# A change to a kernel

A Trainium2 kernel in Tile. Each change is traced through the code before it is run; then its result is given, and at the end why.

## The inputs

From the reference program:

~~~python
kernel_name = 'mk_seq_postln_d2_jaxref_r4_1926a8'
~~~

The reference program's inputs, by name, type and shape:

~~~text
L0_attn_x: float32 [4, 1024, 256]
L0_attn_conv_weight: float32 [256, 1, 4]
L0_attn_conv_bias: float32 [256]
L0_attn_Wr_w: float32 [256, 256]
L0_attn_Wr_b: float32 [256]
L0_attn_Wi_w: float32 [256, 256]
L0_attn_Wi_b: float32 [256]
L0_attn_log_a: float32 [256]
L0_attn_out_w: float32 [256, 256]
L0_attn_norm_w: float32 [256]
L0_ffn_W1: float32 [256, 1024]
L0_ffn_b1: float32 [1024]
L0_ffn_W2: float32 [1024, 256]
L0_ffn_b2: float32 [256]
L1_attn_in_proj_w: float32 [512, 256]
L1_attn_conv_w: float32 [256, 1, 4]
L1_attn_conv_b: float32 [256]
L1_attn_x_proj_w: float32 [33, 256]
L1_attn_dt_proj_w: float32 [256, 1]
L1_attn_dt_proj_b: float32 [256]
L1_attn_A_log: float32 [256, 16]
L1_attn_out_proj_w: float32 [256, 256]
L1_ffn_w1: float32 [256, 1024]
L1_ffn_b1: float32 [1024]
L1_ffn_w2: float32 [1024, 256]
L1_ffn_b2: float32 [256]
~~~

## The kernel

This version passes the check below. Lines that stand in the diff are not repeated here, as marked.

~~~python
from contextlib import ExitStack
import concourse.bass as bass
import concourse.tile as tile
from concourse import mybir
from concourse.masks import make_identity
from concourse._compat import with_exitstack
F32 = mybir.dt.float32
F32R = mybir.dt.float32r
AF = mybir.ActivationFunctionType
ALU = mybir.AluOpType
P = 128
D = 256
T = 512
NS = 4
INTER = 1024
# ... lines 16 to 21 stand in the diff
    tc: tile.TileContext,
    x: bass.AP,
    conv0_w: bass.AP,
    conv0_b: bass.AP,
    wrT: bass.AP,
    wr_b: bass.AP,
    wiT: bass.AP,
    wi_b: bass.AP,
    log_a: bass.AP,
    out_wT: bass.AP,
    norm_w: bass.AP,
    f0_w1: bass.AP,
    f0_b1: bass.AP,
    f0_w2: bass.AP,
    f0_b2: bass.AP,
    in_projT: bass.AP,
    conv1_w: bass.AP,
    conv1_b: bass.AP,
    x_projT: bass.AP,
    dt_w: bass.AP,
    dt_b: bass.AP,
    a_log: bass.AP,
    out_projT: bass.AP,
    f1_w1: bass.AP,
    f1_b1: bass.AP,
    f1_w2: bass.AP,
    f1_b2: bass.AP,
    out: bass.AP,
# ... lines 50 to 71 stand in the diff
    G.memset(mhalf, -0.5)
    lnhalf = ctile([P, 1], "lnhalf")
# ... lines 74 to 118 stand in the diff
    V.tensor_scalar(sp3, sp, 0.25, 1.0 / 3.0, op0=ALU.mult, op1=ALU.add)
    V.tensor_tensor(sp3, sp3, sp, ALU.mult)
    V.scalar_tensor_tensor(sp3, sp3, 0.5, sp, op0=ALU.add, op1=ALU.mult)
    V.scalar_tensor_tensor(sp3, sp3, 1.0, sp, op0=ALU.add, op1=ALU.mult)
    V.tensor_tensor(sp3, sp3, sp2, ALU.subtract)
    V.tensor_scalar(near, la, 4.0, None, op0=ALU.is_gt)
    V.tensor_tensor(sp3, sp3, near, ALU.mult)
    V.tensor_tensor(sp2, sp2, sp3, ALU.add)
    V.tensor_scalar(rate, sp2, -8.0, -1e-30, op0=ALU.mult, op1=ALU.min)
# ... lines 128 to 205 stand in the diff
        for a, b in ((0, 0), (0, 1), (1, 0)):
# ... lines 207 to 423 stand in the diff
        for n in range(NST):
# ... lines 425 to 448 stand in the diff
                        V.tensor_scalar(acc[:, s, :], pt[:, q, :], ct[:, s, n : n + 1], None, op0=ALU.mult)
# ... lines 450 to 534 stand in the diff
    import numpy as np
    g = {k: np.asarray(v) for k, v in inputs.items()}
    xp = g["L1_attn_x_proj_w"]
    nst = (xp.shape[0] - 1) // 2
    xp = np.concatenate([xp[2 * nst :], xp[: 2 * nst]], axis=0)
    return [
        ("x", g["L0_attn_x"]),
        ("conv0_w", g["L0_attn_conv_weight"][:, 0, :]),
        ("conv0_b", g["L0_attn_conv_bias"]),
        ("wrT", g["L0_attn_Wr_w"].T),
        ("wr_b", g["L0_attn_Wr_b"]),
        ("wiT", g["L0_attn_Wi_w"].T),
        ("wi_b", g["L0_attn_Wi_b"]),
        ("log_a", g["L0_attn_log_a"]),
        ("out_wT", g["L0_attn_out_w"].T),
        ("norm_w", g["L0_attn_norm_w"]),
        ("f0_w1", g["L0_ffn_W1"]),
        ("f0_b1", g["L0_ffn_b1"]),
        ("f0_w2", g["L0_ffn_W2"]),
        ("f0_b2", g["L0_ffn_b2"]),
        ("in_projT", g["L1_attn_in_proj_w"].T),
        ("conv1_w", g["L1_attn_conv_w"][:, 0, :]),
        ("conv1_b", g["L1_attn_conv_b"]),
        ("x_projT", xp.T),
        ("dt_w", g["L1_attn_dt_proj_w"][:, 0]),
        ("dt_b", g["L1_attn_dt_proj_b"]),
        ("a_log", g["L1_attn_A_log"]),
        ("out_projT", g["L1_attn_out_proj_w"].T),
        ("f1_w1", g["L1_ffn_w1"]),
        ("f1_b1", g["L1_ffn_b1"]),
        ("f1_w2", g["L1_ffn_w2"]),
        ("f1_b2", g["L1_ffn_b2"]),
    ]
def kernel(**inputs):
    import numpy as _np
    import concourse.bacc as _bacc
    import concourse.tile as _tile
    from concourse import mybir as _mybir
    from concourse.bass_utils import run_bass_kernel_spmd as _run
    nc = _bacc.Bacc("TRN2", target_bir_lowering=False, num_devices=1)
    arrays, args = {}, []
    for name, a in _layout(inputs):
        a = _np.ascontiguousarray(a)
        arrays[f"in_{name}_dram"] = a
        args.append(nc.dram_tensor(f"in_{name}_dram", a.shape, _mybir.dt.from_np(a.dtype), kind="ExternalInput").ap())
# ... lines 580 to 586 stand in the diff
~~~

## The check

Each version is built for the chip and then run in the instruction-level simulator with its race detector on. The run must end, and the outputs must be finite and agree with the reference within bounds. A version can fail by a data race, a semaphore race, a deadlock, NaN or inf, wrong values, a read of memory that it has not written, or a refusal by the build. The simulator fills memory that was never written with NaN and refuses most reads of bytes that still belong to an earlier tile. Tile gives a tile its slot at its first write; tiles of one tag take their slots in the order in which the code first writes them, while other ready work may be reordered; a deadlock over slots is found when the kernel is built.

## Change 1, to the kernel above

~~~diff
--- before.py
+++ after.py
@@ -16,6 +16,10 @@
 NI = INTER // P
 NST = 16
 LE_SET = "natural_log_exp_and_others"
+FIRST = [256, 512, 256]
+LAST = [512, 256, 256]
+HBUFS = 8
+CONV = [0, 0]
 @with_exitstack
 def kernel_body(
     ctx: ExitStack,
@@ -50,22 +54,38 @@
 ):
     nc = tc.nc
     NB, L, _ = x.shape
-    NHALF = L // T
-    NBLK = NB * NHALF
     cp = ctx.enter_context(tc.tile_pool(name="const", bufs=1))
     wk = ctx.enter_context(tc.tile_pool(name="work", bufs=2))
     ps = ctx.enter_context(tc.tile_pool(name="psum", bufs=2, space=bass.MemoryType.PSUM))
     dr = ctx.enter_context(tc.tile_pool(name="dram", bufs=2, space=bass.MemoryType.DRAM))
     V, S, G, TE = nc.vector, nc.scalar, nc.gpsimd, nc.tensor
+    blocks = []
+    for b in range(NB):
+        cuts = [T] * (L // T)
+        if b == 0:
+            cuts = FIRST
+        elif b == NB - 1:
+            cuts = LAST
+        t0 = 0
+        for n in cuts:
+            blocks.append((b, t0, n))
+            t0 += n
+    NBLK = len(blocks)
     def ctile(shape, name, dt=F32):
         return cp.tile(shape, dt, tag=name, name=name)
     uid = [0]
     def wtile(shape, tag, bufs, dt=F32):
         uid[0] += 1
         return wk.tile(shape, dt, tag=tag, name=f"{tag}_{uid[0]}", bufs=bufs)
-    def ptile(shape, tag="mm", bufs=4):
+    def ptile(shape, tag, bufs=2):
         uid[0] += 1
         return ps.tile(shape, F32, tag=tag, name=f"{tag}_{uid[0]}", bufs=bufs)
+    def load_x(k):
+        b, t0, n = blocks[k]
+        xn = wtile([P, NS, D], "xn", 1)
+        nc.sync.dma_start(xn[:, : n // P, :], x[b, t0 : t0 + n, :].rearrange("(s p) d -> p s d", p=P))
+        return xn
+    xn_first = load_x(0)
     ident = ctile([P, P], "ident")
     make_identity(nc, ident)
     mhalf = ctile([P, NS], "mhalf")
@@ -74,45 +94,47 @@
     G.memset(lnhalf, -0.6931471805599453)
     tiny = ctile([P, 1], "tiny")
     G.memset(tiny, 1e-18)
-    def load_vec(src, name, n=2):
+    def load_vec(src, name, n=2, q=None):
         t = ctile([P, n], name)
-        nc.sync.dma_start(t, src.rearrange("(c p) -> p c", p=P))
+        (q or nc.sync).dma_start(t, src.rearrange("(c p) -> p c", p=P))
         return t
-    def load_mat(src, name, eng=None):
+    def load_mat(src, name, q=None):
         k, m = src.shape
         t = ctile([P, k // P, m], name)
-        (eng or nc.sync).dma_start(t, src.rearrange("(c p) m -> p c m", p=P))
+        (q or nc.sync).dma_start(t, src.rearrange("(c p) m -> p c m", p=P))
         return t
+    la = load_vec(log_a, "la", q=nc.scalar)
     c0w = ctile([P, 2, 4], "c0w")
     nc.sync.dma_start(c0w, conv0_w.rearrange("(c p) k -> p c k", p=P))
     c0b = load_vec(conv0_b, "c0b")
-    la = load_vec(log_a, "la")
+    wr_sb = load_mat(wrT, "wr_sb", q=nc.scalar)
     rb = load_vec(wr_b, "rb")
     ib = load_vec(wi_b, "ib")
-    wr_sb = load_mat(wrT, "wr_sb")
     wi_sb = load_mat(wiT, "wi_sb")
     ow_sb = load_mat(out_wT, "ow_sb")
     nw = ctile([P, D], "nw")
     nc.sync.dma_start(nw, norm_w.partition_broadcast(P))
     V.tensor_scalar(rb, rb, 0.5, None, op0=ALU.mult)
     V.tensor_scalar(ib, ib, 0.5, None, op0=ALU.mult)
+    def ln_group():
+        return tc.keep_in_program_order(S.preload_act_table_set(LE_SET))
     sp = ctile([P, 2], "sp")
     sp2 = ctile([P, 2], "sp2")
     sp3 = ctile([P, 2], "sp3")
+    near = ctile([P, 2], "near")
     rate = ctile([P, 2], "rate")
     rate_h = ctile([P, 2], "rate_h")
     clip_r = ctile([P, 2], "clip_r")
     clip_s = ctile([P, 2], "clip_s")
+    S.preload_act_table_set(LE_SET)
     S.activation(sp, la, AF.Abs)
     S.activation(sp, sp, AF.Exp, scale=-1.0)
-    S.preload_act_table_set(LE_SET)
     S.activation(sp2, sp, AF.Ln, bias=1.0)
     V.tensor_scalar(sp3, sp, 1.0, -1.0, op0=ALU.add, op1=ALU.add)
     V.tensor_tensor(sp3, sp, sp3, ALU.subtract)
     V.tensor_tensor(sp2, sp2, sp3, ALU.add)
     V.tensor_scalar(sp3, la, -1.0, 0.0, op0=ALU.mult, op1=ALU.max)
     V.tensor_tensor(sp2, sp2, sp3, ALU.add)
-    near = ctile([P, 2], "near")
     V.tensor_scalar(near, sp, 1.0, None, op0=ALU.add)
     V.reciprocal(sp, near)
     V.tensor_scalar(sp, sp, -1.0, 1.0, op0=ALU.mult, op1=ALU.add)
@@ -128,78 +150,90 @@
     V.tensor_scalar(rate_h, rate, 0.5, None, op0=ALU.mult)
     V.tensor_scalar(sp3, rate, -1.0, None, op0=ALU.mult)
     V.reciprocal(sp2, sp3)
-    V.tensor_scalar(clip_r, sp2, 32.23619130191664, None, op0=ALU.mult)
+    V.tensor_scalar(clip_r, sp2, 32.23619130191664, -1.0, op0=ALU.mult, op1=ALU.add)
     V.tensor_scalar(clip_s, sp2, 160.0, None, op0=ALU.mult)
-    def split(src, name, tag):
+    def split(src, name, eng):
         k, m = src.shape
-        kc = k // P
-        hi = ctile([P, kc, m], name + "h", F32R)
-        lo = ctile([P, kc, m], name + "l", F32R)
-        for c in range(kc):
-            st = wtile([P, NI, T], "hid", 1)
-            st = st.rearrange("p a b -> p (a b)")[:, :m]
-            nc.sync.dma_start(st, src[c * P : (c + 1) * P, :])
-            G.tensor_copy(hi[:, c, :], st)
-            V.tensor_tensor(lo[:, c, :], st, hi[:, c, :].bitcast(F32), ALU.subtract)
+        hi = ctile([P, k // P, m], name + "h", F32R)
+        lo = ctile([P, k // P, m], name + "l", F32R)
+        for c in range(k // P):
+            for at in range(0, m, T):
+                st = wtile([P, T], "hid", HBUFS)
+                nc.sync.dma_start(st, src[c * P : (c + 1) * P, at : at + T])
+                h, l = hi[:, c, at : at + T], lo[:, c, at : at + T]
+                (eng.copy if eng is S else eng.tensor_copy)(h, st)
+                V.tensor_tensor(l, st, h.bitcast(F32), ALU.subtract)
         return hi, lo
+    ones = ctile([33, P], "ones", F32R)
     def bias_rows(src, name):
-        st = ctile([1, D], name + "s")
-        nc.sync.dma_start(st, src.rearrange("(o d) -> o d", o=1))
-        return st
-    W1 = [None, None]
-    W2 = [None, None]
-    B1 = [None, None]
-    B2 = [None, None]
-    def load_ffn(i, w1, b1, w2, b2):
-        W1[i] = split(w1, f"w1_{i}", "st")
-        B1[i] = load_vec(b1, f"b1_{i}", NI)
-        W2[i] = load_mat(w2, f"w2_{i}")
-        t = ctile([P, D], f"b2_{i}")
-        nc.sync.dma_start(t, b2.partition_broadcast(P))
-        B2[i] = t
-    load_ffn(0, f0_w1, f0_b1, f0_w2, f0_b2)
-    ip_hi, ip_lo = split(in_projT, "ip", "st")
-    c1w = ctile([P, 2, 4], "c1w")
-    nc.sync.dma_start(c1w, conv1_w.rearrange("(c p) k -> p c k", p=P))
-    c1b = load_vec(conv1_b, "c1b")
-    xp_w = load_mat(x_projT, "xp_w")
-    V.tensor_scalar(xp_w, xp_w, 0.5, None, op0=ALU.mult)
-    dtw = load_vec(dt_w, "dtw")
-    dtb = load_vec(dt_b, "dtb")
-    a_sb = ctile([P, 2, NST], "a_sb")
-    nc.sync.dma_start(a_sb, a_log.rearrange("(c p) n -> p c n", p=P))
-    S.activation(a_sb, a_sb, AF.Exp)
-    V.tensor_scalar(a_sb, a_sb, -1.0, None, op0=ALU.mult)
-    op_sb = load_mat(out_projT, "op_sb")
-    load_ffn(1, f1_w1, f1_b1, f1_w2, f1_b2)
+        t = ctile([33, D], name, F32R)
+        st = wtile([P, T], "c_t", 2)
+        hi = wtile([P, T], "c_e", 2, F32R)
+        G.memset(st[:33, 0:D], 0.0)
+        V.tensor_copy(t, st[:33, 0:D])
+        nc.sync.dma_start(st[0:1, 0:D], src.rearrange("(o d) -> o d", o=1))
+        nc.sync.dma_start(st[32:33, 0:D], src.rearrange("(o d) -> o d", o=1))
+        V.tensor_copy(t[0:1, :], st[0:1, 0:D])
+        V.tensor_copy(hi[32:33, 0:D], st[32:33, 0:D])
+        V.tensor_tensor(t[32:33, :], st[32:33, 0:D], hi[32:33, 0:D].bitcast(F32), ALU.subtract)
+        return t
+    W1, B1, W2, B2 = [None, None], [None, None], [None, None], [None, None]
+    IP, xp_w, dtw, dtb, a_sb, c1w, c1b, op_sb = ([None] for _ in range(8))
+    def weights_1():
+        W1[0] = split(f0_w1, "w1_0", S)
+        B1[0] = load_vec(f0_b1, "b1_0", NI)
+        W2[0] = load_mat(f0_w2, "w2_0", q=nc.scalar)
+        fill = wtile([P, T], "dtB", 1)
+        G.memset(fill[:33, :P], 1.0)
+        V.tensor_copy(ones, fill[:33, :P])
+        B2[0] = bias_rows(f0_b2, "b2_0")
+        IP[0] = split(in_projT, "ip", G)
+        c1w[0] = ctile([P, 2, 4], "c1w")
+        nc.sync.dma_start(c1w[0], conv1_w.rearrange("(c p) k -> p c k", p=P))
+        c1b[0] = load_vec(conv1_b, "c1b")
+        xp_w[0] = load_mat(x_projT, "xp_w")
+        V.tensor_scalar(xp_w[0], xp_w[0], 0.5, None, op0=ALU.mult)
+        dtw[0] = load_vec(dt_w, "dtw")
+        dtb[0] = load_vec(dt_b, "dtb")
+        a_sb[0] = ctile([P, 2, NST], "a_sb")
+        nc.sync.dma_start(a_sb[0], a_log.rearrange("(c p) n -> p c n", p=P))
+        S.activation(a_sb[0], a_sb[0], AF.Exp)
+        V.tensor_scalar(a_sb[0], a_sb[0], -1.0, None, op0=ALU.mult)
+    def weights_2():
+        op_sb[0] = load_mat(out_projT, "op_sb")
+        W1[1] = split(f1_w1, "w1_1", G)
+        B1[1] = load_vec(f1_b1, "b1_1", NI)
+        W2[1] = load_mat(f1_w2, "w2_1")
+        B2[1] = bias_rows(f1_b2, "b2_1")
     state = ctile([P, 2, NST], "state")
     carry_h = ctile([P, 2], "carry_h")
     carry_s = ctile([P, 2], "carry_s")
     halo0 = ctile([P, 2, 3], "halo0")
     halo1 = ctile([P, 2, 3], "halo1")
-    def layernorm_stats(v, mv, s):
-        st = wtile([P, 6], "bnst", 4)
+    def layernorm_stats(v, mv, s, mm):
+        st = wtile([P, 6], "bnst" + mm, 4)
         V.bn_stats(st, v[:, s, :])
         V.bn_aggr(mv[:, s, :], st)
-    def layernorm_fin(v, mv, dst):
-        nm = wtile([P, NS], "nm", 3)
-        rs = wtile([P, NS], "rs", 3)
-        G.tensor_scalar(nm, mv[:, :, 0], -1.0, None, op0=ALU.mult)
-        G.tensor_scalar(rs, mv[:, :, 1], 1e-5, None, op0=ALU.add)
-        G.tensor_tensor(rs, rs, mhalf, ALU.pow)
-        for s in range(NS):
-            G.tensor_scalar(dst[:, s, :], v[:, s, :], nm[:, s : s + 1], rs[:, s : s + 1],
-                            op0=ALU.add, op1=ALU.mult)
-    def transpose_split(src):
+    def layernorm_fin(v, mv, dst, ns, mm):
+        nm = wtile([P, NS], "nm" + mm, 2)
+        rs = wtile([P, NS], "rs" + mm, 2)
+        G.tensor_scalar(nm[:, :ns], mv[:, :ns, 0], -1.0, None, op0=ALU.mult)
+        G.tensor_scalar(rs[:, :ns], mv[:, :ns, 1], 1e-5, None, op0=ALU.add)
+        G.tensor_tensor(rs[:, :ns], rs[:, :ns], mhalf[:, :ns], ALU.pow)
+        G.tensor_tensor(nm[:, :ns], nm[:, :ns], rs[:, :ns], ALU.mult)
+        for s in range(ns):
+            S.activation(dst[:, s, :], v[:, s, :], AF.Identity, scale=rs[:, s : s + 1], bias=nm[:, s : s + 1])
+    def transpose_split(src, ns, mm):
         hi = wtile([P, 2, T], "th", 1, F32R)
         lo = wtile([P, 2, T], "tl", 1, F32R)
-        for c in range(2):
-            pt = ptile([P, T])
-            for s in range(NS):
+        n = ns * P
+        for c in range(2):
+            pt = ptile([P, T], mm)
+            for s in range(ns):
                 TE.transpose(pt[:, s * P : (s + 1) * P], src[:, s, c * P : (c + 1) * P], ident)
-            S.copy(hi[:, c, :], pt)
-            V.tensor_tensor(lo[:, c, :], pt, hi[:, c, :].bitcast(F32), ALU.subtract)
-            yield
+            S.copy(hi[:, c, :n], pt[:, :n])
+            V.tensor_tensor(lo[:, c, :n], pt[:, :n], hi[:, c, :n].bitcast(F32), ALU.subtract)
+            yield 1.2
         return hi, lo
     def mm3(dst, lhs, rhs, lsl, rsl, kc=2):
         n = 0
@@ -207,217 +241,234 @@
             for c in range(kc):
                 TE.matmul(dst, lhs[a][:, c, lsl], rhs[b][:, c, rsl], start=(n == 0), stop=(n == 3 * kc - 1))
                 n += 1
-    def ffn(i, src):
-        xt = yield from transpose_split(src)
-        hid = wtile([P, NI, T], "hid", 1)
+    def ffn(i, src, ns, mm):
+        n = ns * P
+        xt = yield from transpose_split(src, ns, mm)
+        hid = []
         for f in range(NI):
-            ph = ptile([P, T])
-            mm3(ph, W1[i], xt, slice(f * P, (f + 1) * P), slice(0, T))
-            S.activation(hid[:, f, :], ph, AF.Relu, bias=B1[i][:, f : f + 1])
-            yield
-        v = wtile([P, NS, D], "v", 2)
-        mv = wtile([P, NS, 2], "mv", 3)
-        G.tensor_tensor(v, src, B2[i].rearrange("p (o d) -> p o d", o=1).to_broadcast([P, NS, D]), ALU.add)
-        for s2 in range(NS // 2):
-            po = ptile([P, 2, D])
+            ph = ptile([P, T], mm)
+            mm3(ph[:, :n], W1[i], xt, slice(f * P, (f + 1) * P), slice(0, n))
+            h = wtile([P, T], "hid", HBUFS)
+            S.activation(h[:, :n], ph[:, :n], AF.Relu, bias=B1[i][:, f : f + 1])
+            hid.append(h)
+            yield 1.3
+        mv = wtile([P, NS, 2], "mv" + mm, 3)
+        pos = []
+        for s2 in range(ns // 2):
+            po = ptile([P, 2, D], mm)
+            TE.matmul(po, ones, B2[i].rearrange("p (o d) -> p o d", o=1).to_broadcast([33, 2, D]),
+                      start=True, stop=False)
+            pos.append(po)
+        for f in range(NI):
+            for s in range(ns):
+                TE.matmul(pos[s // 2][:, s % 2, :], hid[f][:, s * P : (s + 1) * P], W2[i][:, f, :],
+                          start=False, stop=(s % 2 == 1 and f == NI - 1))
+            yield 0.43 * ns
+        for s2 in range(ns // 2):
+            sl = src[:, 2 * s2 : 2 * s2 + 2, :]
+            V.tensor_tensor(sl, pos[s2], sl, ALU.add)
             for q in range(2):
-                s = 2 * s2 + q
-                for f in range(NI):
-                    TE.matmul(po[:, q, :], hid[:, f, s * P : (s + 1) * P], W2[i][:, f, :],
-                              start=(f == 0), stop=(f == NI - 1))
-                yield
-            V.tensor_tensor(v[:, 2 * s2 : 2 * s2 + 2, :], po, v[:, 2 * s2 : 2 * s2 + 2, :], ALU.add)
-            for q in range(2):
-                layernorm_stats(v, mv, 2 * s2 + q)
-            yield
-        return v, mv
-    def stage_a(k):
-        b, half = divmod(k, NHALF)
-        xn = wtile([P, NS, D], "xn", 1)
-        nc.sync.dma_start(xn, x[b, half * T : (half + 1) * T, :].rearrange("(s p) d -> p s d", p=P))
+                layernorm_stats(src, mv, 2 * s2 + q, mm)
+            yield 1.4
+        return src, mv
+    def conv(dst, src, w, bias, n, mode, tag):
+        if mode == 0:
+            V.tensor_scalar(dst, src[:, 0:n], w[:, 0:1], bias, op0=ALU.mult, op1=ALU.add)
+        else:
+            S.activation(dst, src[:, 0:n], AF.Identity, scale=w[:, 0:1], bias=bias)
+        for t in range(1, 4):
+            if t < mode:
+                p = wtile([P, T], tag, 2)[:, :n]
+                if t == 1 or mode == 5:
+                    G.tensor_scalar(p, src[:, t : t + n], w[:, t : t + 1], 0.0, op0=ALU.mult, op1=ALU.add)
+                else:
+                    S.activation(p, src[:, t : t + n], AF.Copy, scale=w[:, t : t + 1])
+                G.tensor_tensor(dst, dst, p, ALU.add)
+            else:
+                V.scalar_tensor_tensor(dst, src[:, t : t + n], w[:, t : t + 1], dst, op0=ALU.mult, op1=ALU.add)
+    def with_halo(tag, src, halo, c, n, first, last):
+        t = wtile([P, T + 3], f"{tag}{c}", 1)
+        if first:
+            G.memset(t[:, 0:3], 0.0)
+        else:
+            G.tensor_copy(t[:, 0:3], halo[:, c, :])
+        S.copy(t[:, 3 : n + 3], src)
+        if not last:
+            G.tensor_copy(halo[:, c, :], t[:, n : n + 3])
+        return t
+    def stage_a(k, xn=None):
+        mm = "mm2"
+        b, t0, n = blocks[k]
+        ns, first, last = n // P, t0 == 0, t0 + n == L
+        if xn is None:
+            xn = load_x(k)
         xcs = []
         for c in range(2):
-            pt = ptile([P, T])
-            for s in range(NS):
+            pt = ptile([P, T], mm)
+            for s in range(ns):
                 TE.transpose(pt[:, s * P : (s + 1) * P], xn[:, s, c * P : (c + 1) * P], ident)
-            xt = wtile([P, T + 3], f"xt{c}", 1)
-            if half == 0:
-                G.memset(xt[:, 0:3], 0.0)
-            else:
-                G.tensor_copy(xt[:, 0:3], halo0[:, c, :])
-            S.copy(xt[:, 3 : T + 3], pt)
-            if half < NHALF - 1:
-                G.tensor_copy(halo0[:, c, :], xt[:, T : T + 3])
-            xc = wtile([P, T], f"xc{c}", 1)
-            V.tensor_scalar(xc, xt[:, 0:T], c0w[:, c, 0:1], c0b[:, c : c + 1], op0=ALU.mult, op1=ALU.add)
-            for t in range(1, 4):
-                V.scalar_tensor_tensor(xc, xt[:, t : t + T], c0w[:, c, t : t + 1], xc, op0=ALU.mult, op1=ALU.add)
+            xt = with_halo("xt", pt[:, :n], halo0, c, n, first, last)
+            xc = wtile([P, T], f"xc{c}", 1)[:, :n]
+            conv(xc, xt, c0w[:, c, :], c0b[:, c : c + 1], n, CONV[0], "a_e")
             xcs.append(xc)
-            yield
+            yield 2.1
         rr, ee, tis = [], [], []
         for c in range(2):
-            pr = ptile([P, T])
-            for ci in range(2):
-                TE.matmul(pr, wr_sb[:, ci, c * P : (c + 1) * P], xcs[ci], start=(ci == 0), stop=(ci == 1))
-            thr = wtile([P, T], "a_thr", 2)
-            S.activation(thr, pr, AF.Tanh, scale=0.5, bias=rb[:, c : c + 1])
-            rr.append(thr)
-            yield
-            pi = ptile([P, T])
-            for ci in range(2):
-                TE.matmul(pi, wi_sb[:, ci, c * P : (c + 1) * P], xcs[ci], start=(ci == 0), stop=(ci == 1))
-            thi = wtile([P, T], "a_thi", 2)
-            S.activation(thi, pi, AF.Tanh, scale=0.5, bias=ib[:, c : c + 1])
-            tis.append(thi)
-            yield
-        for c in range(2):
-            e = wtile([P, T], "a_e", 2)
+            for w, bias, tag, lst in ((wr_sb, rb, "a_thr", rr), (wi_sb, ib, "a_thi", tis)):
+                pr = ptile([P, T], mm)[:, :n]
+                for ci in range(2):
+                    TE.matmul(pr, w[:, ci, c * P : (c + 1) * P], xcs[ci], start=(ci == 0), stop=(ci == 1))
+                th = wtile([P, T + 1], tag, 2)[:, :n]
+                S.activation(th, pr, AF.Tanh, scale=0.5, bias=bias[:, c : c + 1])
+                lst.append(th)
+                yield 1.7
+        for c in range(2):
+            e = wtile([P, T], "a_e", 2)[:, :n]
             S.activation(e, rr[c], AF.Exp, scale=rate[:, c : c + 1], bias=rate[:, c : c + 1])
             S.activation(e, e, AF.Relu, scale=-1.0, bias=1.0)
-            G.tensor_scalar(rr[c], rr[c], 1.0, clip_r[:, c : c + 1], op0=ALU.add, op1=ALU.min)
+            V.tensor_scalar(rr[c], rr[c], clip_r[:, c : c + 1], 1.0, op0=ALU.min, op1=ALU.add)
             V.scalar_tensor_tensor(xcs[c], tis[c], 1.0, xcs[c], op0=ALU.add, op1=ALU.mult)
             ee.append(e)
-            yield
-        bb = xcs
-        S.preload_act_table_set(LE_SET)
-        for c in range(2):
-            S.activation(ee[c], ee[c], AF.Ln, bias=tiny)
-        hs = []
-        for c in range(2):
-            S.activation(ee[c], ee[c], AF.Exp, scale=0.5, bias=lnhalf)
-            V.scalar_tensor_tensor(bb[c], ee[c], 5e-4, bb[c], op0=ALU.max, op1=ALU.mult)
-            cum = wtile([P, T + 1], f"cum{c}", 1)
-            if half == 0:
+            if c == 0:
+                yield 1.0
+        pl = ln_group()
+        with tc.issue_after(pl.ins):
+            for c in range(2):
+                S.activation(ee[c], ee[c], AF.Ln, bias=tiny)
+            for c in range(2):
+                S.activation(ee[c], ee[c], AF.Exp, scale=0.5, bias=lnhalf)
+        yield 3.5
+        for c in range(2):
+            V.scalar_tensor_tensor(xcs[c], ee[c], 5e-4, xcs[c], op0=ALU.max, op1=ALU.mult)
+            cum = wtile([P, T + 1], "a_thi", 2)
+            if first:
                 G.memset(cum[:, 0:1], 0.0)
             else:
                 G.tensor_copy(cum[:, 0:1], carry_s[:, c : c + 1])
-            V.tensor_tensor_scan(cum[:, 1 : T + 1], rr[c], clip_s[:, c : c + 1].to_broadcast([P, T]),
+            V.tensor_tensor_scan(cum[:, 1 : n + 1], rr[c], clip_s[:, c : c + 1].to_broadcast([P, n]),
                                  cum[:, 0:1], op0=ALU.add, op1=ALU.min)
-            yield
-            G.tensor_tensor(rr[c], cum[:, 1 : T + 1], cum[:, 0:T], ALU.subtract)
+            yield 1.2
+            G.tensor_tensor(rr[c], cum[:, 1 : n + 1], cum[:, 0:n], ALU.subtract)
             S.activation(rr[c], rr[c], AF.Exp, scale=rate_h[:, c : c + 1])
-            h = wtile([P, T], f"h{c}", 1)
-            V.tensor_tensor_scan(h, rr[c], bb[c],
-                                 0.0 if half == 0 else carry_h[:, c : c + 1], op0=ALU.mult, op1=ALU.add)
-            if half < NHALF - 1:
-                G.tensor_copy(carry_s[:, c : c + 1], cum[:, T : T + 1])
-                G.tensor_copy(carry_h[:, c : c + 1], h[:, T - 1 : T])
-            hs.append(h)
-            yield
-        v = wtile([P, NS, D], "v", 2)
-        mv = wtile([P, NS, 2], "mv", 3)
+            V.tensor_tensor_scan(xcs[c], rr[c], xcs[c],
+                                 0.0 if first else carry_h[:, c : c + 1], op0=ALU.mult, op1=ALU.add)
+            if not last:
+                G.tensor_copy(carry_s[:, c : c + 1], cum[:, n : n + 1])
+                G.tensor_copy(carry_h[:, c : c + 1], xcs[c][:, n - 1 : n])
+            yield 1.2
+        v = wtile([P, NS, D], "y1", 2)
+        mv = wtile([P, NS, 2], "mv" + mm, 3)
         ms = wtile([P, NS], "ms", 2)
-        pos = []
-        for s2 in range(NS // 2):
-            po = ptile([P, 2, D])
+        for s2 in range(ns // 2):
+            po = ptile([P, 2, D], mm)
+            mq = ms[:, 2 * s2 : 2 * s2 + 2]
             for q in range(2):
                 s = 2 * s2 + q
                 for c in range(2):
-                    TE.matmul(po[:, q, :], hs[c][:, s * P : (s + 1) * P], ow_sb[:, c, :],
+                    TE.matmul(po[:, q, :], xcs[c][:, s * P : (s + 1) * P], ow_sb[:, c, :],
                               start=(c == 0), stop=(c == 1))
                 S.activation(v[:, s, :], po[:, q, :], AF.Square, accum_out=ms[:, s : s + 1])
-            pos.append(po)
-            yield
-        G.tensor_scalar(ms, ms, 1.0 / D, 1e-6, op0=ALU.mult, op1=ALU.add)
-        G.tensor_tensor(ms, ms, mhalf, ALU.pow)
-        for s in range(NS):
-            V.scalar_tensor_tensor(v[:, s, :], pos[s // 2][:, s % 2, :], ms[:, s : s + 1], nw,
-                                   op0=ALU.mult, op1=ALU.mult)
-            G.tensor_tensor(v[:, s, :], v[:, s, :], xn[:, s, :], ALU.add)
-            layernorm_stats(v, mv, s)
-        yield
-        y = wtile([P, NS, D], "y1", 1)
-        layernorm_fin(v, mv, y)
-        yield
-        return y
+            G.tensor_scalar(mq, mq, 1.0 / D, 1e-6, op0=ALU.mult, op1=ALU.add)
+            G.tensor_tensor(mq, mq, mhalf[:, 0:2], ALU.pow)
+            for q in range(2):
+                s = 2 * s2 + q
+                V.scalar_tensor_tensor(v[:, s, :], po[:, q, :], ms[:, s : s + 1], nw,
+                                       op0=ALU.mult, op1=ALU.mult)
+                G.tensor_tensor(v[:, s, :], v[:, s, :], xn[:, s, :], ALU.add)
+                layernorm_stats(v, mv, s, mm)
+            yield 2.0
+        layernorm_fin(v, mv, v, ns, mm)
+        yield 1.5
+        return v
     def stage_b(k, y):
-        v, mv = yield from ffn(0, y)
-        x2 = wtile([P, NS, D], "x2", 2)
-        layernorm_fin(v, mv, x2)
-        yield
+        mm = "mm1"
+        ns = blocks[k][2] // P
+        v, mv = yield from ffn(0, y, ns, mm)
+        x2 = wtile([P, NS, D], "x2", 3)
+        layernorm_fin(v, mv, x2, ns, mm)
+        yield 1.5
         return x2
     def stage_c(k, x2):
-        b, half = divmod(k, NHALF)
-        hi, lo = yield from transpose_split(x2)
+        mm = "mm1"
+        b, t0, n = blocks[k]
+        ns, first, last = n // P, t0 == 0, t0 + n == L
+        xt = yield from transpose_split(x2, ns, mm)
         xss = []
         for c in range(2):
-            pi = ptile([P, T])
-            mm3(pi, (ip_hi, ip_lo), (hi, lo), slice(c * P, (c + 1) * P), slice(0, T))
-            xi = wtile([P, T + 3], f"xt{c}", 1)
-            if half == 0:
-                G.memset(xi[:, 0:3], 0.0)
-            else:
-                G.tensor_copy(xi[:, 0:3], halo1[:, c, :])
-            S.copy(xi[:, 3 : T + 3], pi)
-            if half < NHALF - 1:
-                G.tensor_copy(halo1[:, c, :], xi[:, T : T + 3])
-            xs = wtile([P, T], f"u{c}", 2)
-            th = wtile([P, T], "c_t", 2)
-            V.tensor_scalar(xs, xi[:, 0:T], c1w[:, c, 0:1], c1b[:, c : c + 1], op0=ALU.mult, op1=ALU.add)
-            for t in range(1, 4):
-                V.scalar_tensor_tensor(xs, xi[:, t : t + T], c1w[:, c, t : t + 1], xs, op0=ALU.mult, op1=ALU.add)
+            pi = ptile([P, T], mm)[:, :n]
+            mm3(pi, IP[0], xt, slice(c * P, (c + 1) * P), slice(0, n))
+            xi = with_halo("xi", pi, halo1, c, n, first, last)
+            xs = wtile([P, T], f"u{c}", 2)[:, :n]
+            th = wtile([P, T], "c_t", 2)[:, :n]
+            conv(xs, xi, c1w[0][:, c, :], c1b[0][:, c : c + 1], n, CONV[1], "c_e")
             S.activation(th, xs, AF.Tanh, scale=0.5)
             V.scalar_tensor_tensor(xs, th, 1.0, xs, op0=ALU.add, op1=ALU.mult)
             xss.append(xs)
-            yield
-        g2 = wtile([P, NS, D], "g2", 1)
-        for s2 in range(NS // 2):
-            pz = ptile([P, 2, D])
+            yield 2.8
+        g2 = wtile([P, NS, D], "g2", 2)
+        for s2 in range(ns // 2):
+            pz = ptile([P, 2, D], mm)
             for q in range(2):
                 s = 2 * s2 + q
-                mm3(pz[:, q, :], (hi, lo), (ip_hi, ip_lo), slice(s * P, (s + 1) * P), slice(D, 2 * D))
+                mm3(pz[:, q, :], xt, IP[0], slice(s * P, (s + 1) * P), slice(D, 2 * D))
             zs = g2[:, 2 * s2 : 2 * s2 + 2, :]
             S.activation(zs, pz, AF.Tanh, scale=0.5)
             V.scalar_tensor_tensor(zs, zs, 1.0, pz, op0=ALU.add, op1=ALU.mult)
-            yield
-        px = ptile([P, T])
-        for c in range(2):
-            TE.matmul(px[:33, :], xp_w[:, c, :], xss[c], start=(c == 0), stop=(c == 1))
-        xp = wtile([33, T], "c_e", 2)
-        S.copy(xp, px[:33, :])
+            yield 1.3
+        px = ptile([P, T], mm)[:33, :n]
+        for c in range(2):
+            TE.matmul(px, xp_w[0][:, c, :], xss[c], start=(c == 0), stop=(c == 1))
+        xp = wtile([33, T], "c_e", 2)[:, :n]
+        S.copy(xp, px)
         xd = dr.tile([17, T], F32, tag="xd", name=f"xd_{k}", bufs=2)
-        nc.sync.dma_start(xd, xp[0:17, :])
-        dtB = wtile([P, T], "dtB", 1)
-        nc.sync.dma_start(dtB, xd[0].partition_broadcast(P))
-        pc = ptile([P, NS, 33])
-        for s in range(NS):
+        nc.sync.dma_start(xd[:, :n], xp[0:17, :])
+        dtB = wtile([P, T], "dtB", 1)[:, :n]
+        nc.sync.dma_start(dtB, xd[0, :n].partition_broadcast(P))
+        pc = ptile([P, NS, 33], mm)
+        for s in range(ns):
             TE.transpose(pc[:, s, :], xp[:, s * P : (s + 1) * P], ident[:33, :33])
         ct = wtile([P, NS, NST], "ct", 2)
-        V.tensor_scalar(ct, pc[:, :, 17:33], 0.25, None, op0=ALU.mult)
-        yield
-        us, dts, dl = [], [], []
-        for c in range(2):
-            pre = wtile([P, T], f"dt{c}", 2)
-            G.tensor_scalar(pre, dtB, dtw[:, c : c + 1], dtb[:, c : c + 1], op0=ALU.mult, op1=ALU.add)
-            e = wtile([P, T], "c_e", 2)
+        V.tensor_scalar(ct[:, :ns, :], pc[:, :ns, 17:33], 0.25, None, op0=ALU.mult)
+        yield 1.7
+        dts, es = [], []
+        for c in range(2):
+            pre = wtile([P, T], f"dt{c}", 2)[:, :n]
+            G.tensor_scalar(pre, dtB, dtw[0][:, c : c + 1], dtb[0][:, c : c + 1], op0=ALU.mult, op1=ALU.add)
+            e = wtile([P, T], "c_e", 2)[:, :n]
             S.activation(e, pre, AF.Abs)
             S.activation(e, e, AF.Exp, scale=-1.0)
-            dl.append((pre, e))
-        yield
-        S.preload_act_table_set(LE_SET)
-        for c in range(2):
-            pre, e = dl[c]
-            t = wtile([P, T], "c_t", 2)
-            S.activation(t, e, AF.Ln, bias=1.0)
-            w = wtile([P, T], "dtB", 1)
-            G.tensor_scalar(w, e, 1.0, -1.0, op0=ALU.add, op1=ALU.add)
-            G.tensor_tensor(w, e, w, ALU.subtract)
-            V.tensor_tensor(t, t, w, ALU.add)
+            dts.append(pre)
+            es.append(e)
+            if c == 0:
+                yield 1.5
+        pl = ln_group()
+        ts = []
+        with tc.issue_after(pl.ins):
+            for c in range(2):
+                t = wtile([P, T], "c_t", 2)[:, :n]
+                S.activation(t, es[c], AF.Ln, bias=1.0)
+                ts.append(t)
+        yield 2.5
+        for c in range(2):
+            pre, e, t = dts[c], es[c], ts[c]
+            w = wtile([P, T], "dtB", 1)[:, :n]
+            G.tensor_scalar(w, e, 1.0, 1.0, op0=ALU.mult, op1=ALU.add)
+            V.scalar_tensor_tensor(w, w, -1.0, e, op0=ALU.add, op1=ALU.subtract)
+            G.tensor_tensor(t, t, w, ALU.subtract)
             V.tensor_tensor(t, t, e, ALU.min)
             V.scalar_tensor_tensor(pre, pre, 0.0, t, op0=ALU.max, op1=ALU.add)
             V.tensor_tensor(xss[c], pre, xss[c], ALU.mult)
-            us.append(xss[c])
-            dts.append(pre)
-            yield
-        return xd, us, dts, ct, g2
+            yield 2.4
+        return xd, xss, dts, ct, g2
     def stage_s(k, pre):
-        half = k % NHALF
+        b, t0, n_ = blocks[k]
+        ns, first, last = n_ // P, t0 == 0, t0 + n_ == L
         xd, us, dts, ct, g2 = pre
         acc = wtile([P, NS, D], "acc", 1)
         bbs = {}
         def load_b(n):
-            bb = wtile([P, T], "Bb", 4)
-            nc.sync.dma_start(bb, xd[1 + n].partition_broadcast(P))
+            bb = wtile([P, T], "Bb", 4)[:, :n_]
+            nc.sync.dma_start(bb, xd[1 + n, :n_].partition_broadcast(P))
             bbs[n] = bb
         for n in range(3):
             load_b(n)
@@ -425,24 +476,27 @@
             if n + 3 < NST:
                 load_b(n + 3)
             bb = bbs[n]
-            hs = []
+            hs = wtile([P, 2, T], "hs", 2)
             for c in range(2):
-                pa = ptile([P, T], "dA", 2)
-                S.activation(pa, dts[c], AF.Exp, scale=a_sb[:, c, n : n + 1])
-                db = wtile([P, T], "dB", 3)
-                G.tensor_tensor(db, us[c], bb, ALU.mult)
-                h = wtile([P, T], "hs", 4)
-                V.tensor_tensor_scan(h, pa, db, 0.0 if half == 0 else state[:, c, n : n + 1],
+                pa = ptile([P, T], "dA")[:, :n_]
+                db = wtile([P, T], "dB", 3)[:, :n_]
+                with tc.high_priority(offset=200):
+                    S.activation(pa, dts[c], AF.Exp, scale=a_sb[0][:, c, n : n + 1])
+                    G.tensor_tensor(db, us[c], bb, ALU.mult)
+                V.tensor_tensor_scan(hs[:, c, :n_], pa, db, 0.0 if first else state[:, c, n : n + 1],
                                      op0=ALU.mult, op1=ALU.add)
-                if half < NHALF - 1:
-                    G.tensor_copy(state[:, c, n : n + 1], h[:, T - 1 : T])
-                hs.append(h)
-            for s2 in range(NS // 2):
-                pt = ptile([P, 2, D], "hT", 2)
-                for q in range(2):
-                    s = 2 * s2 + q
-                    for c in range(2):
-                        TE.transpose(pt[:, q, c * P : (c + 1) * P], hs[c][:, s * P : (s + 1) * P], ident)
+                if c == 0:
+                    yield
+            if not last:
+                V.tensor_copy(state[:, :, n : n + 1], hs[:, :, n_ - 1 : n_])
+            yield
+            for s2 in range(ns // 2):
+                pt = ptile([P, 2, D], "hT")
+                with tc.high_priority(offset=300):
+                    for q in range(2):
+                        s = 2 * s2 + q
+                        for c in range(2):
+                            TE.transpose(pt[:, q, c * P : (c + 1) * P], hs[:, c, s * P : (s + 1) * P], ident)
                 for q in range(2):
                     s = 2 * s2 + q
                     if n == 0:
@@ -450,85 +504,112 @@
                     else:
                         V.scalar_tensor_tensor(acc[:, s, :], pt[:, q, :], ct[:, s, n : n + 1], acc[:, s, :],
                                                op0=ALU.mult, op1=ALU.add)
-            yield
+                yield
         return acc, g2
-    def stage_d(k, acc, g2, x2):
-        b, half = divmod(k, NHALF)
-        G.tensor_tensor(g2, acc, g2, ALU.mult)
+    def stage_d1(k, acc, g2, x2):
+        mm = "mm2"
+        ns = blocks[k][2] // P
+        G.tensor_tensor(g2[:, :ns, :], acc[:, :ns, :], g2[:, :ns, :], ALU.mult)
         ygs = []
         for c in range(2):
-            pt = ptile([P, T])
-            for s in range(NS):
+            pt = ptile([P, T], mm)
+            for s in range(ns):
                 TE.transpose(pt[:, s * P : (s + 1) * P], g2[:, s, c * P : (c + 1) * P], ident)
-            yg = wtile([P, T], "c_t", 2)
-            S.copy(yg, pt)
+            yg = wtile([P, T + 1], "a_thr", 2)[:, : ns * P]
+            S.copy(yg, pt[:, : ns * P])
             ygs.append(yg)
-            yield
-        v = wtile([P, NS, D], "v", 2)
-        mv = wtile([P, NS, 2], "mv", 3)
-        for s2 in range(NS // 2):
-            po = ptile([P, 2, D])
+            yield 1.5
+        v = wtile([P, NS, D], "x3", 1)
+        mv = wtile([P, NS, 2], "mv" + mm, 3)
+        for s2 in range(ns // 2):
+            po = ptile([P, 2, D], mm)
             for q in range(2):
                 s = 2 * s2 + q
                 for c in range(2):
-                    TE.matmul(po[:, q, :], ygs[c][:, s * P : (s + 1) * P], op_sb[:, c, :],
+                    TE.matmul(po[:, q, :], ygs[c][:, s * P : (s + 1) * P], op_sb[0][:, c, :],
                               start=(c == 0), stop=(c == 1))
             V.tensor_tensor(v[:, 2 * s2 : 2 * s2 + 2, :], po, x2[:, 2 * s2 : 2 * s2 + 2, :], ALU.add)
             for q in range(2):
-                layernorm_stats(v, mv, 2 * s2 + q)
-            yield
-        x3 = wtile([P, NS, D], "x3", 1)
-        layernorm_fin(v, mv, x3)
-        yield
-        v, mv = yield from ffn(1, x3)
-        layernorm_fin(v, mv, v)
-        nc.sync.dma_start(out[b, half * T : (half + 1) * T, :].rearrange("(s p) d -> p s d", p=P), v)
-        yield
-    ys, x2s, pres, accs = {}, {}, {}, {}
-    def run_a(k):
-        ys[k] = yield from stage_a(k)
-    def run_bc(k):
+                layernorm_stats(v, mv, 2 * s2 + q, mm)
+            yield 2.0
+        layernorm_fin(v, mv, v, ns, mm)
+        yield 1.5
+        return v
+    def stage_d2(k, x3):
+        mm = "mm2"
+        b, t0, n = blocks[k]
+        v, mv = yield from ffn(1, x3, n // P, mm)
+        layernorm_fin(v, mv, v, n // P, mm)
+        nc.sync.dma_start(out[b, t0 : t0 + n, :].rearrange("(s p) d -> p s d", p=P), v[:, : n // P, :])
+        yield 1.5
+    ys, x2s, pres, accs, x3s = {}, {}, {}, {}, {}
+    def run_a(k, xn=None):
+        ys[k] = yield from stage_a(k, xn)
+    def run_b(k):
         x2s[k] = yield from stage_b(k, ys.pop(k))
+    def run_c(k):
         pres[k] = yield from stage_c(k, x2s[k])
     def run_s(k):
         accs[k] = yield from stage_s(k, pres.pop(k))
-    def run_d(k):
+    def run_d1(k):
         acc, g2 = accs.pop(k)
-        yield from stage_d(k, acc, g2, x2s.pop(k))
+        x3s[k] = yield from stage_d1(k, acc, g2, x2s.pop(k))
+    def run_d2(k):
+        yield from stage_d2(k, x3s.pop(k))
+    def prio(g, off):
+        while True:
+            with tc.high_priority(offset=off):
+                w = next(g, -1.0)
+            if w is not None and w < 0:
+                return
+            yield w
     def chain(*gens):
         for g in gens:
             yield from g
-    def weave(main, streams):
-        n_main = NST
+    def weave(main, n_main, streams):
         done = [0.0] * len(streams)
         live = [True] * len(streams)
-        for i, _ in enumerate(main):
+        i = -1
+        while True:
+            with tc.high_priority(offset=0):
+                if next(main, 1.0) is not None:
+                    break
+            i += 1
             for j, (g, n) in enumerate(streams):
-                while live[j] and done[j] < n * (i + 1) / n_main:
-                    try:
-                        next(g)
-                        done[j] += 1
-                    except StopIteration:
+                while live[j] and done[j] < n * 1.0 * (i + 1 + 0) / n_main:
+                    w = next(g, -1.0)
+                    if w is not None and w < 0:
                         live[j] = False
+                    else:
+                        done[j] += 1.0 if w is None else w
         for j, (g, _) in enumerate(streams):
-            for _ in g:
-                pass
-    N_STEPS = 64
-    for _ in chain(run_a(0), run_bc(0)):
+            for w in g:
+                done[j] += 1.0 if w is None else w
+    WA, WB, WC, WD = 24.0, 31.0, 21.0, 40.0
+    for _ in run_a(0, xn_first):
         pass
-    if NBLK > 1:
-        for _ in run_a(1):
-            pass
+    weights_1()
+    for _ in chain(run_b(0), run_c(0), run_a(1)):
+        pass
+    weights_2()
     for j in range(NBLK):
-        rest = []
-        if j > 0:
-            rest.append(run_d(j - 1))
-        if j + 1 < NBLK:
-            rest.append(run_bc(j + 1))
-        if j + 2 < NBLK:
-            rest.append(run_a(j + 2))
-        weave(run_s(j), [(chain(*rest), N_STEPS)])
-    for _ in run_d(NBLK - 1):
+        f = [blocks[i][2] / T if i < NBLK else 0.0 for i in range(j + 4)]
+        order = "CB|DEA"
+        streams = []
+        for spec in order.split("|"):
+            gs, w = [], 0.0
+            if j == 0:
+                spec = {"0": "bcB", "1": "aA"}[str(len(streams))] if len(streams) < 2 else ""
+            for ch in spec:
+                k = {"C": j + 1, "B": j + 2, "D": j - 1, "E": j - 1, "A": j + 3, "b": 1, "c": 1, "a": 2}[ch]
+                if not 0 <= k < NBLK or (ch == "A" and 3 != 3):
+                    continue
+                gs.append(prio({"C": run_c, "c": run_c, "B": run_b, "b": run_b, "A": run_a, "a": run_a,
+                           "D": run_d1, "E": run_d2}[ch](k), 0))
+                w += {"C": WC, "B": WB, "A": WA, "D": 9.0, "E": 31.0}[ch.upper()] * f[k]
+            streams.append((chain(*gs), w))
+        weave(run_s(j), NST * (2 + blocks[j][2] // P // 2), streams)
+    for _ in chain(run_d1(NBLK - 1), run_d2(NBLK - 1)):
         pass
 _OUTS = [((4, 1024, 256), "float32")]
 def _layout(inputs):
@@ -580,7 +661,7 @@
     for i, (shape, dtype) in enumerate(_OUTS):
         dt = _mybir.dt.from_np(_np.dtype(dtype))
         args.append(nc.dram_tensor(f"out_{i}_dram", shape, dt, kind="ExternalOutput").ap())
-    with _tile.TileContext(nc) as tc:
+    with _tile.TileContext(nc, schedule_with_timeline_sim=True) as tc:
         kernel_body(tc, *args)
     r = _run(nc, [arrays], core_ids=[0])
     return r.results[0]["out_0_dram"]
~~~

### Trace

**Step 1, the hunks in order.**
- Constants: `FIRST`, `LAST`, `HBUFS = 8`, `CONV = [0, 0]`.
- Setup: `blocks` holds (b, t0, n). `ptile` needs a tag (mm1, mm2, dA, hT, 2 each). `load_x` uses tag xn.
- Vector loads partly move to the scalar queue; `near` is created earlier; `clip_r` loses 1.
- `split` stages through "hid" ([P, T], 8 slots). `bias_rows` builds a 33-row F32R tile; weights load in two functions.
- `layernorm_fin` moves to ScalarE. `transpose_split` and `ffn` take ns and a PSUM tag; `hid` becomes eight tiles; the bias goes through the PE.
- `conv`, `with_halo`, stages a to d2: widths become n, several buffers merge (h into xc, cum into a_thi, yg into a_thr).
- `stage_s`: joint `hs`, state copied on VectorE, priorities.
- `weave`: two streams, weighted yields. `TileContext` gets a flag.

**Step 2, blocks.** With NB=4 and L=1024, the widths are 256,512,256 | 512,512 | 512,512 | 512,256,256, so NBLK=10. Each batch sums to 1024 and ns is 4 or 2, always even, so `ns // 2` loses nothing. `first = t0 == 0` and `last = t0 + n == L` replace the half test. Partial tiles are written and read over the same `:ns` or `:n`; `ct[:, :ns, :]` and `xn[:, : n // P, :]` match their readers.

**Step 3, space.** PSUM: four tags × 2 slots is 8 banks, exactly all.
SBUF is close, so bytes per partition, small tiles rounded to 32:
- const: W1 4×8192=32768, W2 16384, ip 8192, wr/wi/ow/op 8192, nw 1024, b2 2048, ident+ones 1024: 69632. Small tiles about 1376. Total 71008.
- work at 2048 or 4096 per tile: xn 4096, hid 16384, c_t 4096, c_e 4096, dtB 2048, th+tl 8192, xc 4096, a_e 4096, y1 8192, x2 12288, g2 8192, u 8192, dt 8192, acc 4096, Bb 8192, dB 6144, hs 8192, x3 4096: 122880.
- xt, xi, a_thr, a_thi: 8×2080=16640. Stats and ct: 1280.

The sum is 211808 against about 212992 (208 KiB). It fits by roughly 1.2 KiB; an unseen builder reservation could matter.

**Step 4, the bias through PSUM.** `t` rows 0 and 32 hold the rounded bias and the remainder; the other rows are zeroed from `st[:33, 0:D]`. Partition starts are 0 and 32, and `hi[32:33]` is written before it is read. `TE.matmul(po, ones, ...)` with start=True writes all [2, D], one 2 KiB bank. Do the following matmuls clear it? They all have `start=False`, so they add where the bits are set. The q=0 half never gets its own stop: each bank's only stop=True is on its last matmul, q=1 at f = NI - 1; the Trainium skill's PSUM page says last_mm has no observable effect on hardware, which does not speak for the simulator. The two `pos` tiles are separate banks, so interleaving them over f disturbs nothing.

**Step 5, arithmetic rewrites.** min(th+1, c) = min(th, c−1)+1 agrees with the new `clip_r`. In stage c, w becomes ((e+1)−1)−e, the negative of the old one, and `t - w` restores the sign. LayerNorm: rs·v + (−mean·rs) equals the old form. In `ffn`, src + bias + PSUM is unchanged. The scan into `xcs[c]` reads and writes the same indices; the old h then serves the matmuls and `carry_h`. `cum` writes 0..n and is read over 0..n. State: both scans of n read `state` before the joint copy replaces it.

**Step 6, engine legality.** GpSimd operands (`mq`, `nm`, `rs`, `t`, `w`, `st`) are all SBUF. VectorE instructions take at most one PSUM tensor: `zs` with `pz`, `pos[s2]` with `sl`, `pa` with `db`.

**Step 7, can "hid" deadlock?** Both `run_b` (mm1) and `run_d2` (mm2) need eight slots of one 8-slot tag. If their writes interleave, it can be that neither reaches its releasing matmuls. So the code order must be traced. Yields before hidden writes: C 21.1 (ns=4) or 19.8 (ns=2), transposes 2.4; D 8.5 or 6.5, then 2.4. h7 starts 9.1 after h0.
- j=0: no E; a single user.
- j=1: totals 41.5 and 44. E0's h7 at 18.0/44=.41; B3's h0 at 22.2/41.5=.53.
- j=2, 4: h7 at 20.0/64=.31; B's h0 at 23.5/52=.45.
- j=3: totals 52 and 44. E2's h7 at .409; B5's h0 at .452. In 64ths, 27 against 29.
- j=5: .385 against .452. j=6: .385 against 23.5/36.5=.64. j=7: .50 against 22.2/26=.85.
- j=8, 9: no B.

The eight writes of E always precede B's first, so B waits only on releases that E reaches through mm2 by itself.

**Step 8, th and tl with one slot.** At j=3, B5's first transpose is emitted at 21.1/52=.406 (trip 26), before E2's ph7 (trip 27). Is that circular? B5's copy waits for E2's mm3 on ph7. E2 uses mm2 and hid slots ahead of B5's and needs nothing from B5; other ready work may pass the waiting copy. At j=8, E7's th follows C9's, and C9 needs nothing of E's. Within a first chunk hi and lo are both written before the yield, so the two tags keep one order.

**Step 9, other tags across streams.** x2 has 3 slots: x2[j+2] waits for D1(j−1), which starts the other stream. g2 has 2: C(j+1) waits for that same D1. y1 has 2: A(j+3) waits for B(j+1), already emitted; at j=0, for b(1). Bb holds n..n+3, four slots. c_e takes xp, e0, e1 in turn, and xp is released by its transposes and DMA. dtB is done before w begins.

**Step 10, Python ordering.** `ys.pop(2)` at j=0 runs at 51.96/67.5=.77, while a(2) finishes at 23.8/36=.66, so the key exists. Leftovers are drained before the next j, so `pres` is set; `accs` is set because `weave` runs `run_s(j)` to its end, and `x3s` because `run_d1` precedes `run_d2` in one chain. No `with` block spans a yield. `keep_in_program_order(...).ins` and the timeline flag cannot be judged from the printed lines.

**Step 11, weighing.** No certain fault was found. The riskiest access is the shared "hid" tag, closed by E's eight writes preceding B's in every j, narrowest at j=3. After it come the 1.2 KiB space margin and the one-slot th. The forecast is that it passes, with a slot deadlock the likeliest alternative.

Verdict before the run: it passes the check (chance of passing: 76 in 100).

### Result

The version passed the check.

## Why change 1 passed

A near version deadlocked:

~~~text
DeadlockException: Deadlock detected!
Tile hid_1585_6628 (needed by I-6629, InstActivation from kernel.py::252) is waiting for a slot of tag 'hid' of pool 'work' (bufs=8); all of that tag's slots are held by hid_1538_6438, hid_1542_6461, hid_1551_6490, hid_1556_6520, hid_1567_6551, hid_1572_6581, hid_1578_6598, hid_1582_6612.
Tile mm1_1597_6668 (needed by I-6669, InstMatmult from kernel.py::242) is waiting for a slot of tag 'mm1' of pool 'psum' (bufs=2); all of that tag's slots are held by mm1_1584_6621, mm1_1591_6645.
[cut]
~~~

From that version to this one (the hunks that bear on the fault; 8 others are left out):

~~~diff
--- before.py
+++ after.py
@@ -17,8 +17,8 @@
 NST = 16
 LE_SET = "natural_log_exp_and_others"
-VERBOSE = False
-FIRST=[512,512]
-LAST=[512,512]
+FIRST = [256, 512, 256]
+LAST = [512, 256, 256]
 HBUFS = 8
+CONV = [0, 0]
 @with_exitstack
 def kernel_body(
@@ -571,24 +594,20 @@
     weights_2()
     for j in range(NBLK):
-        s1, s2, w1, w2 = [], [], 0.0, 0.0
         f = [blocks[i][2] / T if i < NBLK else 0.0 for i in range(j + 4)]
-        if j == 0:
-            s1.append(run_b(1))
-            s2.append(run_a(2))
-            w1 += WB * f[1]
-            w2 += WA * f[2]
-        if j + 1 < NBLK:
-            s1.append(run_c(j + 1))
-            w1 += WC * f[j + 1]
-        if j + 2 < NBLK:
-            s1.append(run_b(j + 2))
-            w1 += WB * f[j + 2]
-        if j > 0:
-            s2 += [run_d1(j - 1), run_d2(j - 1)]
-            w2 += WD * f[j - 1]
-        if j + 3 < NBLK:
-            s2.append(run_a(j + 3))
-            w2 += WA * f[j + 3]
-        weave(run_s(j), NST * (2 + blocks[j][2] // P // 2), [(chain(*s1), w1), (chain(*s2), w2)])
+        order = "CB|DEA"
+        streams = []
+        for spec in order.split("|"):
+            gs, w = [], 0.0
+            if j == 0:
+                spec = {"0": "bcB", "1": "aA"}[str(len(streams))] if len(streams) < 2 else ""
+            for ch in spec:
+                k = {"C": j + 1, "B": j + 2, "D": j - 1, "E": j - 1, "A": j + 3, "b": 1, "c": 1, "a": 2}[ch]
+                if not 0 <= k < NBLK or (ch == "A" and 3 != 3):
+                    continue
+                gs.append(prio({"C": run_c, "c": run_c, "B": run_b, "b": run_b, "A": run_a, "a": run_a,
+                           "D": run_d1, "E": run_d2}[ch](k), 0))
+                w += {"C": WC, "B": WB, "A": WA, "D": 9.0, "E": 31.0}[ch.upper()] * f[k]
+            streams.append((chain(*gs), w))
+        weave(run_s(j), NST * (2 + blocks[j][2] // P // 2), streams)
     for _ in chain(run_d1(NBLK - 1), run_d2(NBLK - 1)):
         pass
~~~

The place most likely to break is the shared 8-slot tag `hid`. `ffn` is called by B (mm1) and by E (mm2), and no slot is freed until the closing matmuls, which come after all eight tiles in the code. Slots go out in code order, so interleaved first writes can lock both callers.

The near version shows this. Its message has `hid_1585` waiting with eight holders, and `mm1_1597` waiting too; `mm1_1584` is the number just before `hid_1585`, so the waiter is an mm1 (B) tile.

Its blocks are all 512, so NBLK is 8. At j=5 there is no A, and the second stream weighs only 40 against 52. E's last hidden tile then comes at 20.0/40 = .50, after B's first at 23.5/52 = .452. By trip count the first eight are E's h0 to h6 and B's h0, and B's h1 is the ninth. E's h7 queues behind it. That j is likely; the message does not print it.

The weights and the C, B and D, E, A orders are unchanged. What moves the crossing is `LAST = [512, 256, 256]`. The first j with B and no A is now 7, where C and B weigh 26: .50 against 22.2/26 = .85. The rule on slot order is stated with the check; the slot count and order come from the code.

On a chip. No chip run of this version is shown, and a pass in the simulator leaves that open.

The trace in hindsight. The forecast was right. Step 7 decided it: E's eight writes precede B's first at every j, recounted as .409/.535, .31/.452, .409/.452, .31/.452, .385/.452, .385/.64 and .50/.85 for j=1 to 7. It did not single out the absence of A as what removes the margin. Steps 3, 8 and 10 recount as written: 211808 bytes, trips 26 and 27, .66 against .77. The result settles, for the build and the simulator, the 1.2 KiB space margin, the one-slot `th`, and the calls left open in step 10 (`keep_in_program_order(...).ins` and the timeline flag).

To carry over. When two interleaved streams fill one tag that frees nothing until all its slots are written, compute for every round, above all those where a stage drops out at the tail, whether one stream's last first write precedes the other's first.
